# A change to a kernel

A Trainium2 kernel in Tile for eight cores. Each change is traced through the code before it is run; then its result is given, and at the end why.

## The inputs

From the reference program:

~~~python
kernel_name = 'mk_xattn_ffn_d1_seqx_r2_6a3d5d'
~~~

The reference program's inputs, by name, type and shape, before any split over the cores:

~~~text
x: bfloat16 [2, 2048, 512]
ctx_1024: bfloat16 [2, 128, 512]
L0_xattn_Wq: bfloat16 [512, 512]
L0_xattn_Wk: bfloat16 [512, 512]
L0_xattn_Wv: bfloat16 [512, 512]
L0_xattn_Wo: bfloat16 [512, 512]
L0_xattn_gq: bfloat16 [32]
L0_xattn_bq: bfloat16 [32]
L0_xattn_gk: bfloat16 [32]
L0_xattn_bk: bfloat16 [32]
L0_ffn_Win: bfloat16 [512, 64]
L0_ffn_bin_: bfloat16 [64]
L0_ffn_W1: bfloat16 [64, 16]
L0_ffn_b1: bfloat16 [64, 16]
L0_ffn_W2: bfloat16 [64, 16]
L0_ffn_b2: bfloat16 [64]
L0_ffn_Wout: bfloat16 [64, 512]
L0_ffn_bout: bfloat16 [512]
~~~

## The kernel

This version passes the check below.

~~~python
import concourse.bass as bass
import concourse.tile as tile
from concourse import mybir
from concourse.libnrt import PhysicalAddress
from concourse.replica_groups import get_dma_mask_from_physical, logical_to_physical_core_id
BF = mybir.dt.bfloat16
F32 = mybir.dt.float32
ACT = mybir.ActivationFunctionType
ALU = mybir.AluOpType
AX = mybir.AxisListType
ENG = mybir.EngineType
D = 512
H = 16
HD = 32
KV = 128
M = 64
NT = 4
EPS = 1e-5
SCALE = 1.0 / float(HD) ** 0.5
BOUND = 30.0
ORDER = (
    "cT cTe n10 consts na0 rl0 n11 rx0 k na1 ke n30 gp gpp g4 xT0 gc tm kc xTe0 gb q0 n12 n13 na2 na3 ksq kv "
    "tme qe0 fpp rl1 rx1 c0 fpe kln nm1 kex n32 n31 xT1 sq0 fpc xT2 xTe1 v0 xTe2 fpw ln0 q1 q2 ex0 n33 kn qe1 "
    "cb c1 qe2 qn0 ec kt xT3 kte sq1 xTe3 c2 sq2 v1 s0b s0a ln1 vv vx q3 e0a qe3 av0a ex1 v2 r0a e0b av0b ln2 "
    "ex2 o0a qn1 cs r0b s1b s1a c3 o0b e1a cse oT0 wi0 av1a oTe0 wo0 qn2 r1a o1a e1b av1b sq3 r1b v3 o1b s2b "
    "x2e0 bn0 ln3 s2a nT0 e2a nTe0 ba0 oT1 rsl0 oTe1 wi1 ex3 sg0 wo1 rsx0 e2b sb0 st0 fpool ste0 av2a bn1 h0 "
    "x2e1 ba1 nT1 nTe1 rsl1 qn3 rsx1 r2a s3b hh0 s3a o2a av2b sg1 g0 r2b sb1 o2b st1 gT0 fi0 f0 ste1 oT2 wi2 "
    "y0 h1 oTe2 hh1 wo2 bn2 e3b g1 e3a x2e2 ba2 fl gT1 av3a r3a av3b nT2 rsl2 nTe2 fi1 f1 rsx2 r3b y1 o3a sg2 "
    "o3b oT3a wi3 sb2 oTe3a oT3b st2 wo3a oTe3b ste2 wo3b x2e3b h2 hh2 x2e3a nT3b nT3a g2 nTe3b bn3 flp ba3 "
    "nTe3a fi2 gT2 flx rsl3 rsx3 sg3 f2 sb3 y2 fi3 st3 ste3 h3a h3b hh3a hh3b g3a g3b gT3 f3 y3a y3b"
).split()
ON_ACT = frozenset((
    "cTe ke xTe0 xTe2 xTe3 x2e0 ste0 x2e1 nTe1 sb1 gT0 y0 x2e2 gT1 nTe2 y1 oTe3a oTe3b x2e3b x2e3a nTe3b nTe3a "
    "sb3 y2 gT3 y3a"
).split())
ON_POOL = frozenset((
    "n32 n33 qn0 qn1 qn2 qn3"
).split())
HALVED = "3"
POST = "oT oTe wi wo x2e bn ba rsl rsx nT nTe sg sb st ste h hh g gT fi f y".split()
HEAT = {"": 4, "cT": 3}
def input_shard_spec():
    return {
        "x": ("core_a", ("core_b", "hbm"), None),
        "ctx_1024": ("core_a", None, None),
    }
def kernel(tc, ins, outs):
    nc = tc.nc
    out = outs[0]
    x = ins["x"]
    ctx = ins["ctx_1024"]
    xt_view = x[:, :, :].rearrange("b (p t) d -> p (b t) d", t=NT)
    out_view = out[:, :, :].rearrange("b (r p t) d -> p (b r) t d", t=NT, p=128)
    from contextlib import ExitStack
    with ExitStack() as es:
        const = es.enter_context(tc.tile_pool(name="const", bufs=1))
        work = es.enter_context(tc.tile_pool(name="work", bufs=NT))
        ps_s = es.enter_context(tc.tile_pool(name="ps_s", bufs=2, space=bass.MemoryType.PSUM))
        ps = es.enter_context(tc.tile_pool(name="ps", bufs=4, space=bass.MemoryType.PSUM))
        recvs = [const.tile([128, 8, NT, D], BF, name=f"recv{i}") for i in range(2)]
        ysends = [const.tile([128, NT, D], BF, name=f"ysend{i}") for i in range(2)]
        cc = es.enter_context(tc.collective(replica_groups=[list(range(8))], shared_outs=[r[:] for r in recvs],
                                         sems=4 * (NT + len(HALVED))))
        nc.scalar.preload_act_table_set("natural_log_exp_and_others")
        x_sb = const.tile([128, NT, D], BF, name="x_sb")
        c_sb = const.tile([128, D], BF, name="c_sb")
        wk = const.tile([128, 4, D], BF, name="wk")
        wq = const.tile([128, 4, D], BF, name="wq")
        wv = const.tile([128, 4, D], BF, name="wv")
        wo = const.tile([128, 4, D], BF, name="wo")
        win = const.tile([128, 4, M], BF, name="win")
        wout = const.tile([M + 1, D], BF, name="wout")
        gv = const.tile([HD, 3], BF, name="gv")
        fp = const.tile([M, 50], BF, name="fp")
        def wview(n):
            return ins[n][:, :].rearrange("(k p) n -> p k n", p=128)
        nc.sync.dma_start(c_sb[:], ctx[0, :, :])
        for t in range(2):
            nc.sync.dma_start(x_sb[:, t], xt_view[:, t])
        nc.sync.dma_start(wk[:], wview("L0_xattn_Wk"))
        for i, n in enumerate(("gq", "gk", "bq")):
            nc.sync.dma_start(gv[:, i:i + 1], ins["L0_xattn_" + n][:].unsqueeze(1))
        nc.sync.dma_start(wq[:], wview("L0_xattn_Wq"))
        for t in range(2, NT):
            nc.sync.dma_start(x_sb[:, t], xt_view[:, t])
        nc.sync.dma_start(wv[:], wview("L0_xattn_Wv"))
        nc.sync.dma_start(wo[:], wview("L0_xattn_Wo"))
        nc.sync.dma_start(win[:], wview("L0_ffn_Win"))
        nc.sync.dma_start(wout[0:M, :], ins["L0_ffn_Wout"][:, :])
        nc.sync.dma_start(wout[M:M + 1, :], ins["L0_ffn_bout"][:].unsqueeze(0))
        ident = const.tile([128, 128], BF, name="ident")
        blk = const.tile([128, 4, HD], BF, name="blk")
        dup = const.tile([M, 2, M], BF, name="dup")
        eye2 = const.tile([128, M], BF, name="eye2")
        mean = const.tile([128, 128], BF, name="mean")
        epst = const.tile([128, 1], F32, name="epst")
        gT4 = const.tile([M + 1, NT, 128], BF, name="gT4")
        nc.vector.memset(epst[:], EPS)
        nc.vector.memset(blk[:], 1.0 / HD)
        nc.vector.memset(mean[:], 1.0 / D)
        nc.vector.memset(gT4[M:M + 1, :, :], 1.0)
        with tc.manual_schedule(engines={ENG.Pool}):
            nc.gpsimd.memset(ident[:], 1.0)
            nc.gpsimd.affine_select(out=ident[:], in_=ident[:], pattern=[[-1, 128]], compare_op=ALU.is_equal,
                                    fill=0.0, base=0, channel_multiplier=1)
            nc.gpsimd.affine_select(out=blk[:], in_=blk[:], pattern=[[-HD, 4], [0, HD]], compare_op=ALU.is_ge,
                                    fill=0.0, base=0, channel_multiplier=1)
            nc.gpsimd.affine_select(out=blk[:], in_=blk[:], pattern=[[HD, 4], [0, HD]], compare_op=ALU.is_ge,
                                    fill=0.0, base=HD - 1, channel_multiplier=-1)
            nc.gpsimd.dma_start(fp[:, 0:16], ins["L0_ffn_W1"][:, :])
            nc.gpsimd.dma_start(fp[:, 16:32], ins["L0_ffn_b1"][:, :])
            nc.gpsimd.dma_start(fp[:, 32:48], ins["L0_ffn_W2"][:, :])
            nc.gpsimd.dma_start(fp[:, 48:49], ins["L0_ffn_bin_"][:].unsqueeze(1))
            nc.gpsimd.dma_start(fp[:, 49:50], ins["L0_ffn_b2"][:].unsqueeze(1))
            nc.gpsimd.tensor_copy(dup[:], ident[0:M, 0:M].unsqueeze(1).to_broadcast([M, 2, M]))
            nc.gpsimd.tensor_tensor(eye2[:], ident[:, 0:M], ident[:, M:2 * M], ALU.add)
        blk2 = blk[:].rearrange("p a b -> p (a b)")
        cen = const.tile([128, 128], BF, name="cen")
        zeros = const.tile([128, 512], BF, name="zeros")
        nc.vector.memset(zeros[:], 0.0)
        one = const.tile([HD, 1], BF, name="one")
        nc.vector.memset(one[:], 1.0)
        warm = ps_s.tile([128, 2, 4, 128], F32, name="warm", tag="s")
        def heat(n):
            for _ in range(n):
                nc.tensor.matmul(warm[:, 0].rearrange("p a b -> p (a b)"), zeros[:, 0:128], zeros[:],
                                 start=True, stop=True)
        rep = const.tile([HD, 4, HD], BF, name="rep")
        gp = const.tile([HD, 2], BF, name="gp")
        gsq = const.tile([HD, 2], F32, name="gsq")
        gfl = const.tile([HD, 2], BF, name="gfl")
        flag = const.tile([1, 1], mybir.dt.int32, name="flag")
        g4 = const.tile([128, 2], F32, name="g4")
        gc = const.tile([128, 128], BF, name="gc")
        tmat = const.tile([128, 128], BF, name="tmat")
        gbsel = const.tile([128, 4], BF, name="gbsel")
        cT = const.tile([128, 4, 128], BF, name="cT")
        kT = const.tile([128, 4, 128], BF, name="kT")
        kn = const.tile([128, 4, 128], BF, name="kn")
        kt = const.tile([128, 4, 128], BF, name="kt")
        ec = const.tile([128, H], F32, name="ec")
        vx = const.tile([128, H, HD + 1], BF, name="vx")
        pf = const.tile([128, 25], F32, name="pf")
        bb = const.tile([128, 8], F32, name="bb")
        w1e = const.tile([128, 8, 128], BF, name="w1e")
        nb1e = const.tile([128, 8, 128], BF, name="nb1e")
        w2sel = const.tile([128, 8, M], BF, name="w2sel")
        wb = const.tile([M, 16], F32, name="wb")
        gcon = const.tile([M, 1], F32, name="gcon")
        winc = const.tile([128, 4, M], BF, name="winc")
        mv1 = const.tile([128, NT, 2], F32, name="mv1")
        rs1 = const.tile([128, NT, 1], F32, name="rs1")
        nm1 = const.tile([128, NT, 1], F32, name="nm1")
        out_set = [0]
        P = {}
        S = {}
        def psum(n, shape, dt=F32):
            P[n] = ps.tile(shape, dt, name="p_" + n, tag="m")
            return P[n]
        def sbuf(n, t, shape, dt=BF):
            S[n + t] = work.tile(shape, dt, name=n)
            return S[n + t]
        def evac(n, dst, src):
            if n in ON_ACT:
                nc.scalar.copy(dst, src)
            else:
                nc.vector.tensor_copy(dst, src)
        def transposes(n, en, src, ks):
            mm = en in ON_ACT
            p = psum(n, [128, len(ks), 128], F32 if mm else BF)
            for z, k in enumerate(ks):
                blk_k = src[:, k * 128:(k + 1) * 128]
                if mm:
                    nc.tensor.matmul(p[:, z, :], blk_k, ident[:], start=True, stop=True)
                else:
                    nc.tensor.transpose(p[:, z, :], blk_k, ident[:])
        def proj_T(n, w, rhsT):
            p = psum(n, [128, 4, 128])
            for dt in range(4):
                for k in range(4):
                    nc.tensor.matmul(p[:, dt, :], w[:, k, dt * 128:(dt + 1) * 128], rhsT[:, k, :],
                                     start=(k == 0), stop=(k == 3))
        def rsqrt_eps(dst, tmp, var):
            nc.scalar.activation(tmp, var, ACT.Ln, bias=epst[0:var.shape[0], 0:1])
            nc.scalar.activation(dst, tmp, ACT.Exp, scale=-0.5)
        def consts():
            nc.vector.tensor_tensor(cen[:], ident[:], blk2, ALU.subtract)
            nc.vector.tensor_copy(rep[:], ident[0:HD, 0:HD].unsqueeze(1).to_broadcast([HD, 4, HD]))
        def gp_():
            nc.vector.tensor_tensor(gp[:, 0:1], gv[:, 0:1], gv[:, 1:2], ALU.mult)
            nc.vector.tensor_tensor(gp[:, 1:2], gv[:, 2:3], gv[:, 1:2], ALU.mult)
        def fl():
            nc.gpsimd.tensor_tensor(gsq[:], gp[:], gp[:], ALU.mult)
            nc.gpsimd.tensor_scalar(gfl[:], gsq[:], BOUND * BOUND / HD, None, ALU.is_gt)
        def flp():
            p = psum("flp", [1, 1])
            for z in range(2):
                nc.tensor.matmul(p[:], one[:], gfl[:, z:z + 1], start=(z == 0), stop=(z == 1))
        def flx():
            nc.vector.tensor_copy(flag[:], P["flp"][:])
        def gpp():
            nc.tensor.matmul(psum("gpp", [128, 2])[:], rep[:].rearrange("p a b -> p (a b)"), gp[:],
                             start=True, stop=True)
        def g4_():
            nc.vector.tensor_copy(g4[:], P["gpp"][:])
        def gc_():
            nc.vector.tensor_scalar(gc[:], cen[:], g4[:, 0:1], None, ALU.mult)
        def gb_():
            nc.vector.tensor_scalar(gbsel[:], blk[:, :, 0], g4[:, 1:2], float(HD), ALU.mult, ALU.mult)
        def tm():
            nc.tensor.matmul(psum("tm", [128, 128])[:], cen[:], gc[:], start=True, stop=True)
        def tme():
            nc.vector.tensor_copy(tmat[:], P["tm"][:])
        def cT_():
            transposes("cT", "cTe", c_sb, range(4))
        def cTe():
            evac("cTe", cT[:], P["cT"][:])
        def k_():
            proj_T("k", wk, cT)
        def ke():
            evac("ke", kT[:], P["k"][:])
        def kc():
            nc.tensor.matmul(psum("kc", [128, 4, 128])[:], cen[:], kT[:], start=True, stop=True)
        def ksq():
            nc.scalar.activation(sbuf("sq", "k", [128, 4, 128])[:], P["kc"][:], ACT.Square)
        def kv():
            nc.tensor.matmul(psum("kv", [128, 4, 128])[:], blk2, S["sqk"][:], start=True, stop=True)
        def kln():
            nc.scalar.activation(sbuf("lnv", "k", [128, 4, 128], F32)[:], P["kv"][:], ACT.Ln, bias=epst[:, 0:1])
        def kex():
            nc.scalar.activation(sbuf("rr", "k", [128, 4, 128])[:], S["lnvk"][:], ACT.Exp, scale=-0.5)
        def kn_():
            nc.vector.tensor_tensor(kn[:], P["kc"][:], S["rrk"][:], ALU.mult)
        def kt_():
            nc.tensor.matmul(psum("kt", [128, 4, 128])[:], tmat[:], kn[:], start=True, stop=True)
        def kte():
            evac("kte", kt[:], P["kt"][:])
        def cb():
            p = psum("cb", [128, H])
            for dt in range(4):
                nc.tensor.matmul(p[:, dt * 4:dt * 4 + 4], kn[:, dt, :], gbsel[:], start=True, stop=True)
        def ec_():
            nc.scalar.activation(ec[:], P["cb"][:], ACT.Exp, scale=SCALE)
        def vv():
            p = psum("vv", [128, H, HD])
            for k in range(4):
                nc.tensor.matmul(p[:].rearrange("p h d -> p (h d)"), cT[:, k, :], wv[:, k, :],
                                 start=(k == 0), stop=(k == 3))
        def vx_():
            nc.vector.tensor_tensor(vx[:, :, 0:HD], P["vv"][:], ec[:].unsqueeze(2).to_broadcast([128, H, HD]), ALU.mult)
            nc.vector.tensor_copy(vx[:, :, HD:HD + 1], ec[:].unsqueeze(2))
        def fpp():
            nc.tensor.matmul(psum("fpp", [128, 50])[:], dup[:].rearrange("p a b -> p (a b)"), fp[:],
                             start=True, stop=True)
        def fpe():
            p = P["fpp"]
            nc.vector.tensor_copy(pf[:, 24:25], p[:, 48:49])
            for jj in range(2):
                sl = slice(jj * M, (jj + 1) * M)
                nc.vector.tensor_copy(pf[sl, 0:24].rearrange("p (i j) -> p i j", i=3),
                                      p[sl, 0:48].rearrange("p (i j) -> p i j", i=3)[:, :, jj * 8:jj * 8 + 8])
        def fpw():
            nc.vector.scalar_tensor_tensor(bb[:], pf[:, 0:8], pf[:, 24:25], pf[:, 8:16], ALU.mult, ALU.add)
        def fpc():
            nc.vector.scalar_tensor_tensor(wb[:], fp[:, 0:16], pf[0:M, 24:25], fp[:, 16:32], ALU.mult, ALU.add)
            nc.vector.tensor_tensor(wb[:], wb[:], fp[:, 32:48], ALU.mult)
            nc.vector.tensor_reduce(gcon[:], wb[:], AX.X, ALU.add)
            nc.vector.tensor_tensor(gcon[:], gcon[:], fp[:, 49:50], ALU.add)
        def fpool():
            nc.gpsimd.tensor_copy(w1e[:], pf[:, 0:8].unsqueeze(2).to_broadcast([128, 8, 128]))
            nc.gpsimd.tensor_scalar(nb1e[:], bb[:].unsqueeze(2).to_broadcast([128, 8, 128]), -1.0, 0.0,
                                    ALU.mult, ALU.add)
            nc.gpsimd.tensor_tensor(w2sel[:], eye2[:].unsqueeze(1).to_broadcast([128, 8, M]),
                                    pf[:, 16:24].unsqueeze(2).to_broadcast([128, 8, M]), ALU.mult)
        def cs_():
            p = psum("cs", [128, M])
            for k in range(4):
                nc.tensor.matmul(p[:], mean[:], win[:, k, :], start=(k == 0), stop=(k == 3))
        def cse():
            nc.vector.tensor_tensor(winc[:], win[:], P["cs"][:].unsqueeze(1).to_broadcast([128, 4, M]), ALU.subtract)
        def n1(t, i):
            nc.vector.bn_stats(sbuf("l1st", t, [128, 6], F32)[:], x_sb[:, i, :])
        def na(t, i):
            nc.vector.bn_aggr(mv1[:, i, :], S["l1st" + t][:])
        def rl(t, i):
            j = 1 if i == 0 else NT
            nc.scalar.activation(rs1[:, i:j, :], mv1[:, i:j, 1:2], ACT.Ln, bias=epst[:, 0:1])
        def rx(t, i):
            j = 1 if i == 0 else NT
            nc.scalar.activation(rs1[:, i:j, :], rs1[:, i:j, :], ACT.Exp, scale=-0.5)
        def nm(t, i):
            nc.gpsimd.tensor_tensor(nm1[:, 1:NT, :], mv1[:, 1:NT, 0:1], rs1[:, 1:NT, :], ALU.mult)
            nc.gpsimd.tensor_scalar(nm1[:, 1:NT, :], nm1[:, 1:NT, :], -1.0, 0.0, ALU.mult, ALU.add)
        def n3(t, i):
            xh = sbuf("xh", t, [128, D])
            if "n3" + t in ON_POOL:
                nc.gpsimd.tensor_scalar(xh[:], x_sb[:, i, :], rs1[:, i, :], nm1[:, i, :], ALU.mult, ALU.add)
            else:
                nc.vector.tensor_scalar(xh[:], x_sb[:, i, :], mv1[:, i, 0:1], rs1[:, i, :], ALU.subtract, ALU.mult)
        def xT(t, i):
            transposes("xT" + t, "xTe" + t, S["xh" + t], range(4))
        def xTe(t, i):
            evac("xTe" + t, sbuf("xT", t, [128, 4, 128])[:], P["xT" + t][:])
        def q(t, i):
            proj_T("q" + t, wq, S["xT" + t])
        def qe(t, i):
            evac("qe" + t, sbuf("qT", t, [128, 4, 128])[:], P["q" + t][:])
        def c(t, i):
            nc.tensor.matmul(psum("c" + t, [128, 4, 128])[:], cen[:], S["qT" + t][:], start=True, stop=True)
        def sq(t, i):
            nc.scalar.activation(sbuf("sq", t, [128, 4, 128])[:], P["c" + t][:], ACT.Square)
        def v(t, i):
            nc.tensor.matmul(psum("v" + t, [128, 4, 128])[:], blk2, S["sq" + t][:], start=True, stop=True)
        def ln(t, i):
            nc.scalar.activation(sbuf("lnv", t, [128, 4, 128], F32)[:], P["v" + t][:], ACT.Ln, bias=epst[:, 0:1])
        def ex(t, i):
            nc.scalar.activation(sbuf("rr", t, [128, 4, 128])[:], S["lnv" + t][:], ACT.Exp, scale=-0.5)
        def qn(t, i):
            e_ = nc.gpsimd if "qn" + t in ON_POOL else nc.vector
            e_.tensor_tensor(sbuf("qn", t, [128, 4, 128])[:], S["qT" + t][:], S["rr" + t][:], ALU.mult)
        def s(t, i, h):
            if h == "b":
                return
            ps4 = [ps_s.tile([128, 2, 4, 128], F32, name="p_s", tag="s") for _ in "ab"]
            P["s" + t + "a"], P["s" + t + "b"] = ps4
            for dt in range(4):
                for r in range(4):
                    nc.tensor.matmul(ps4[r // 2][:, r % 2, dt, :], kt[r * HD:(r + 1) * HD, dt, :],
                                     S["qn" + t][r * HD:(r + 1) * HD, dt, :], start=True, stop=True)
        def e(t, i, h):
            nc.scalar.activation(sbuf("pr" + h, t, [128, 2, 4, 128])[:], P["s" + t + h][:], ACT.Exp, scale=SCALE)
        def av(t, i, h):
            p = psum("av" + t + h, [128, 2, 4, HD + 1])
            for rr in range(2):
                r = "ab".index(h) * 2 + rr
                for dt in range(4):
                    nc.tensor.matmul(p[:, rr, dt, :], S["pr" + h + t][:, rr, dt, :], vx[:, dt * 4 + r, :],
                                     start=True, stop=True)
        def r(t, i, h):
            nc.vector.reciprocal(sbuf("rd" + h, t, [128, 2, 4, 1], F32)[:], P["av" + t + h][:, :, :, HD:HD + 1])
        def o(t, i, h):
            if "o" + t not in S:
                sbuf("o", t, [128, H, HD])
            ov = S["o" + t][:].rearrange("p (a r) d -> p r a d", r=4)
            r0 = "ab".index(h) * 2
            nc.vector.tensor_tensor(ov[:, r0:r0 + 2], P["av" + t + h][:, :, :, 0:HD],
                                    S["rd" + h + t][:].to_broadcast([128, 2, 4, HD]), ALU.mult)
        def half(h, n):
            return range(n) if h is None else range("ab".index(h) * n // 2, ("ab".index(h) + 1) * n // 2)
        def cols(h):
            return slice(half(h, D)[0], half(h, D)[-1] + 1)
        def oT(t, i, h=None):
            n = t + (h or "")
            transposes("oT" + n, "oTe" + n, S["o" + t][:].rearrange("p h d -> p (h d)"), half(h, 4))
        def oTe(t, i, h=None):
            n = t + (h or "")
            evac("oTe" + n, sbuf("oT", n, [128, len(half(h, 4)), 128])[:], P["oT" + n][:])
        def wi(t, i):
            nc.tensor.matmul(psum("wo" + t, [128, D])[:], ident[:], x_sb[:, i, :], start=True, stop=False)
        def wo_(t, i, h=None):
            for z, k in enumerate(half(h, 4)):
                nc.tensor.matmul(P["wo" + t][:], S["oT" + t + (h or "")][:, z, :], wo[:, k, :], start=False, stop=(k == 3))
        def x2e(t, i, h=None):
            if "x2" + t not in S:
                sbuf("x2", t, [128, D])
            evac("x2e" + t + (h or ""), S["x2" + t][:, cols(h)], P["wo" + t][:, cols(h)])
        def bn(t, i):
            nc.vector.bn_stats(sbuf("l2st", t, [128, 6], F32)[:], P["wo" + t][:])
        def ba(t, i):
            nc.vector.bn_aggr(sbuf("mv", t, [128, 2], F32)[:], S["l2st" + t][:])
        def rsl(t, i):
            nc.scalar.activation(sbuf("rs", t, [128, 1], F32)[:], S["mv" + t][:, 1:2], ACT.Ln, bias=epst[:, 0:1])
        def rsx(t, i):
            nc.scalar.activation(S["rs" + t][:], S["rs" + t][:], ACT.Exp, scale=-0.5)
        def nT(t, i, h=None):
            n = t + (h or "")
            transposes("nT" + n, "nTe" + n, S["x2" + t], half(h, 4))
        def nTe(t, i, h=None):
            if "nT" + t not in S:
                sbuf("nT", t, [128, 4, 128])
            ks = half(h, 4)
            evac("nTe" + t + (h or ""), S["nT" + t][:, ks[0]:ks[-1] + 1, :], P["nT" + t + (h or "")][:])
        def sg(t, i):
            p = psum("sg" + t, [128, M])
            for k in range(4):
                nc.tensor.matmul(p[:], S["nT" + t][:, k, :], winc[:, k, :], start=(k == 0), stop=(k == 3))
        def sb(t, i):
            d = sbuf("sd", t, [128, 2, M])
            src = P["sg" + t][:].unsqueeze(1).to_broadcast([128, 2, M])
            if "sb" + t in ON_ACT:
                nc.scalar.activation(d[:], src, ACT.Copy, scale=S["rs" + t][:, 0:1])
            else:
                nc.vector.tensor_scalar(d[:], src, S["rs" + t][:, 0:1], None, ALU.mult)
        def st(t, i):
            nc.tensor.matmul(psum("st" + t, [128, 128])[:], S["sd" + t][:].rearrange("p a m -> p (a m)"),
                             ident[:], start=True, stop=True)
        def ste(t, i):
            evac("ste" + t, sbuf("sT", t, [128, 128])[:], P["st" + t][:])
        def h_(t, i, h=None):
            n = len(half(h, 8))
            j = slice(half(h, 8)[0], half(h, 8)[-1] + 1)
            nc.vector.tensor_tensor(sbuf("h", t + (h or ""), [128, n, 128])[:],
                                    S["sT" + t][:].unsqueeze(1).to_broadcast([128, n, 128]), w1e[:, j, :], ALU.mult)
        def hh(t, i, h=None):
            n = t + (h or "")
            j = slice(half(h, 8)[0], half(h, 8)[-1] + 1)
            nc.vector.tensor_tensor(S["h" + n][:], S["h" + n][:], nb1e[:, j, :], ALU.max)
        def g(t, i, h=None):
            if "g" + t not in P:
                psum("g" + t, [M, 128])
            for z, j in enumerate(half(h, 8)):
                nc.tensor.matmul(P["g" + t][:], w2sel[:, j, :], S["h" + t + (h or "")][:, z, :],
                                 start=(j == 0), stop=(j == 7))
        def gT_(t, i):
            if "gT" + t in ON_ACT:
                nc.scalar.activation(gT4[0:M, i, :], P["g" + t][:], ACT.Identity, bias=gcon[:, 0:1])
            else:
                nc.vector.tensor_scalar(gT4[0:M, i, :], P["g" + t][:], gcon[:, 0:1], None, ALU.add)
        def fi(t, i):
            nc.tensor.matmul(psum("f" + t, [128, D])[:], ident[:], S["x2" + t][:], start=True, stop=False)
        def f(t, i):
            nc.tensor.matmul(P["f" + t][:], gT4[:, i, :], wout[:], start=False, stop=True)
        def y(t, i, h=None):
            evac("y" + t + (h or ""), ysends[out_set[0]][:, i, cols(h)], P["f" + t][:, cols(h)])
        steps = dict(consts=consts, gp=gp_, fl=fl, flp=flp, flx=flx, gpp=gpp, g4=g4_, gc=gc_, gb=gb_, tm=tm, tme=tme, cT=cT_, cTe=cTe, k=k_,
                     ke=ke, kc=kc, ksq=ksq, kv=kv, kln=kln, kex=kex, kn=kn_, kt=kt_, kte=kte, cb=cb, ec=ec_, vv=vv,
                     vx=vx_, fpp=fpp, fpe=fpe, fpw=fpw, fpc=fpc, fpool=fpool, cs=cs_, cse=cse)
        tile_steps = dict(n1=n1, na=na, rl=rl, rx=rx, nm=nm, n3=n3, xT=xT, xTe=xTe, q=q, qe=qe, c=c, sq=sq, v=v, ln=ln,
                          ex=ex, qn=qn, s=s, e=e, av=av, r=r, o=o, oT=oT, oTe=oTe, wi=wi, wo=wo_, x2e=x2e, bn=bn,
                          ba=ba, rsl=rsl, rsx=rsx, nT=nT, nTe=nTe, sg=sg, sb=sb, st=st, ste=ste, h=h_, hh=hh, g=g,
                          gT=gT_, fi=fi, f=f, y=y)
        with tc.manual_schedule(engines={ENG.PE, ENG.Activation, ENG.DVE, ENG.Pool}):
            heat(HEAT[""])
            for name in ORDER:
                if name in steps:
                    steps[name]()
                elif name[-1] in "ab":
                    tile_steps[name[:-2]](name[-2], int(name[-2]), name[-1])
                else:
                    tile_steps[name[:-1]](name[-1], int(name[-1]))
                heat(HEAT.get(name, 0))
        def exchange(z0, pieces):
            recv, ysend = recvs[z0], ysends[z0]
            sems = cc.sems[z0 * 2 * (NT + len(HALVED)):]
            for arm in tc.SwitchCoreId([ENG.Pool, ENG.SP], n=256):
                lr = arm.logical % 8
                base = (arm.logical - lr) % 128
                def phys(rank):
                    return logical_to_physical_core_id(base + rank, arm.pa.node_id)
                def mask(rank):
                    return get_dma_mask_from_physical(phys(rank), phys(0))
                if lr == 0 and z0 == 0:
                    cc.wait_entry_barrier(synchronizes=[])
                for j, (t, c) in enumerate(pieces):
                    if lr == 0:
                        nc.sync.dma_start(out_view[:, 0, t, c], ysend[:, t, c])
                        for z, (lo, hi) in enumerate(((1, 4), (4, 8))):
                            inc = sum(bin(mask(o)).count("1") for o in range(lo, hi))
                            cc.wait_inc(sems[2 * j + z], inc, acquire=[recv[:, lo:hi, t, c]])
                            nc.sync.dma_start(out_view[:, lo:hi, t, c], recv[:, lo:hi, t, c])
                    else:
                        pa = PhysicalAddress.from_phys(phys(0), node_id=arm.pa.node_id)
                        cc.remote_dma(recv[:, lr, t, c], ysend[:, t, c], remote_sem=sems[2 * j + lr // 4],
                                      pid=pa.pnc, routing_id=pa.rid, dma_engine_mask=mask(lr))
        exchange(0, [(int(n[1]), cols(n[2:] or None)) for n in ORDER if n[0] == "y"])
        unsafe = nc.values_load(flag[0:1, 0:1], min_val=0, max_val=2 * HD)
        with tc.If(unsafe > 0):
            out_set[0] = 1
            gbB = const.tile([128, 128], BF, name="gbB")
            nc.vector.tensor_copy(gbB[:], g4[:, 1:2].to_broadcast([128, 128]))
            vv()
            nc.vector.tensor_copy(vx[:, :, 0:HD], P["vv"][:])
            for i in range(NT):
                t = str(i)
                sbuf("o", t, [128, H, HD])
                ov = S["o" + t][:].rearrange("p (a r) d -> p r a d", r=4)
                for r_ in range(4):
                    sm = psum("sm", [128, 4, 128])
                    rows = slice(r_ * HD, (r_ + 1) * HD)
                    for dt in range(4):
                        nc.tensor.matmul(sm[:, dt, :], S["qn" + t][rows, dt, :], kt[rows, dt, :], start=True, stop=False)
                        nc.tensor.matmul(sm[:, dt, :], gbB[rows, :], kn[rows, dt, :], start=False, stop=True)
                    mx = work.tile([128, 4, 1], F32, name="mx")
                    nc.vector.tensor_reduce(mx[:, :, 0], sm[:], AX.X, ALU.max)
                    sd_ = work.tile([128, 4, 128], F32, name="sd_")
                    nc.vector.tensor_tensor(sd_[:], sm[:], mx[:].to_broadcast([128, 4, 128]), ALU.subtract)
                    pm = work.tile([128, 4, 128], BF, name="pm")
                    nc.scalar.activation(pm[:], sd_[:], ACT.Exp, scale=SCALE)
                    den = work.tile([128, 4, 1], F32, name="den")
                    nc.vector.tensor_reduce(den[:, :, 0], pm[:], AX.X, ALU.add)
                    nc.vector.reciprocal(den[:], den[:])
                    pt = psum("pt", [128, 4, 128], BF)
                    for dt in range(4):
                        nc.tensor.transpose(pt[:, dt, :], pm[:, dt, :], ident[:])
                    pT = work.tile([128, 4, 128], BF, name="pT")
                    nc.vector.tensor_copy(pT[:], pt[:])
                    av_ = psum("avm", [128, 4, HD])
                    for dt in range(4):
                        nc.tensor.matmul(av_[:, dt, :], pT[:, dt, :], vx[:, dt * 4 + r_, 0:HD], start=True, stop=True)
                    nc.vector.tensor_tensor(ov[:, r_], av_[:], den[:].to_broadcast([128, 4, HD]), ALU.mult)
                for key in ("x2", "nT"):
                    S.pop(key + t)
                P.pop("g" + t)
                for name in POST:
                    tile_steps[name](t, i)
            exchange(1, [(i, cols(None)) for i in range(NT)])
~~~

## The check

Each version is built for the chip and then run in the instruction-level simulator with its race detector on. The run must end, and the outputs must be finite and agree with the reference within bounds. A version can fail by a data race, a semaphore race, a deadlock, NaN or inf, wrong values, a read of memory that it has not written, or a refusal by the build. The simulator fills memory that was never written with NaN and refuses most reads of bytes that still belong to an earlier tile. Tile gives a tile its slot at its first write; tiles of one tag take their slots in the order in which the code first writes them, while other ready work may be reordered; a deadlock over slots is found when the kernel is built.

## Change 1, to the kernel above

~~~diff
--- before.py
+++ after.py
@@ -19,22 +19,22 @@
 SCALE = 1.0 / float(HD) ** 0.5
 BOUND = 30.0
 ORDER = (
-    "cT cTe n10 consts na0 rl0 n11 rx0 k na1 ke n30 gp gpp g4 xT0 gc tm kc xTe0 gb q0 n12 n13 na2 na3 ksq kv "
-    "tme qe0 fpp rl1 rx1 c0 fpe kln nm1 kex n32 n31 xT1 sq0 fpc xT2 xTe1 v0 xTe2 fpw ln0 q1 q2 ex0 n33 kn qe1 "
-    "cb c1 qe2 qn0 ec kt xT3 kte sq1 xTe3 c2 sq2 v1 s0b s0a ln1 vv vx q3 e0a qe3 av0a ex1 v2 r0a e0b av0b ln2 "
-    "ex2 o0a qn1 cs r0b s1b s1a c3 o0b e1a cse oT0 wi0 av1a oTe0 wo0 qn2 r1a o1a e1b av1b sq3 r1b v3 o1b s2b "
-    "x2e0 bn0 ln3 s2a nT0 e2a nTe0 ba0 oT1 rsl0 oTe1 wi1 ex3 sg0 wo1 rsx0 e2b sb0 st0 fpool ste0 av2a bn1 h0 "
-    "x2e1 ba1 nT1 nTe1 rsl1 qn3 rsx1 r2a s3b hh0 s3a o2a av2b sg1 g0 r2b sb1 o2b st1 gT0 fi0 f0 ste1 oT2 wi2 "
-    "y0 h1 oTe2 hh1 wo2 bn2 e3b g1 e3a x2e2 ba2 fl gT1 av3a r3a av3b nT2 rsl2 nTe2 fi1 f1 rsx2 r3b y1 o3a sg2 "
-    "o3b oT3a wi3 sb2 oTe3a oT3b st2 wo3a oTe3b ste2 wo3b x2e3b h2 hh2 x2e3a nT3b nT3a g2 nTe3b bn3 flp ba3 "
-    "nTe3a fi2 gT2 flx rsl3 rsx3 sg3 f2 sb3 y2 fi3 st3 ste3 h3a h3b hh3a hh3b g3a g3b gT3 f3 y3a y3b"
+    "cT n10 cTe consts na0 rl0 n11 k na1 rx0 ke n30 gp gpp g4 xT0 gc gb n12 n13 xTe0 tm kc q0 na2 ksq na3 tme "
+    "rl1 qe0 kv rx1 kln nm1 kex n31 n33 c0 xT1 xT3 sq0 v0 xTe1 xTe3 kn kt q1 cb ln0 kte n32 ex0 qe1 qn0 q3 c1 "
+    "s0b s0a qe3 xT2 ec sq1 fpp xTe2 v1 e0b fpe ln1 fpw ex1 vv q2 vx qn1 c3 fl av0b s1b qe2 e0a s1a sq3 r0b "
+    "av0a o0b cs r0a c2 e1b sq2 o0a av1b cse r1b oT0 o1b v2 v3 e1a ln2 oTe0 wi0 av1a ex2 r1a wo0 ln3 o1a oT1 "
+    "qn2 s2b s2a oTe1 ex3 e2b fpool e2a wi1 wo1 av2b bn0 qn3 ba0 x2e0 nT0 bn1 r2b rsl0 s3b nTe0 s3a av2a ba1 "
+    "x2e1 sg0 rsx0 o2b e3a r2a sb0 e3b nT1 st0 av3a o2a nTe1 r3a oT2 ste0 o3a h0 wi2 av3b oTe2 rsl1 r3b rsx1 "
+    "sg1 hh0 wo2 sb1 st1 ste1 o3b x2e2 g0 oT3a bn2 fi0 gT0 nT2 ba2 oTe3a f0 oT3b h1 y0 rsl2 hh1 wi3 wo3a nTe2 "
+    "rsx2 oTe3b sg2 wo3b bn3 sb2 g1 x2e3b x2e3a st2 fi1 gT1 ste2 nT3b ba3 h2 f1 nTe3b y1 nT3a flp flx fi2 "
+    "nTe3a rsl3 fi3 sg3 hh2 fpc rsx3 g2 sb3 st3 gT2 ste3 h3a f2 y2 h3b hh3a g3a hh3b g3b gT3 f3 y3b y3a"
 ).split()
 ON_ACT = frozenset((
-    "cTe ke xTe0 xTe2 xTe3 x2e0 ste0 x2e1 nTe1 sb1 gT0 y0 x2e2 gT1 nTe2 y1 oTe3a oTe3b x2e3b x2e3a nTe3b nTe3a "
-    "sb3 y2 gT3 y3a"
+    "cTe ke xTe0 xTe1 xTe3 x2e1 oTe2 sb1 ste1 x2e2 gT0 oTe3a nTe2 oTe3b sb2 x2e3b x2e3a gT1 nTe3b y1 nTe3a sb3 "
+    "ste3 y2 gT3 y3b"
 ).split())
 ON_POOL = frozenset((
-    "n32 n33 qn0 qn1 qn2 qn3"
+    "n32 qn3"
 ).split())
 HALVED = "3"
 POST = "oT oTe wi wo x2e bn ba rsl rsx nT nTe sg sb st ste h hh g gT fi f y".split()
@@ -60,7 +60,7 @@
         recvs = [const.tile([128, 8, NT, D], BF, name=f"recv{i}") for i in range(2)]
         ysends = [const.tile([128, NT, D], BF, name=f"ysend{i}") for i in range(2)]
         cc = es.enter_context(tc.collective(replica_groups=[list(range(8))], shared_outs=[r[:] for r in recvs],
-                                         sems=4 * (NT + len(HALVED))))
+                                         sems=2 * NT + 2))
         nc.scalar.preload_act_table_set("natural_log_exp_and_others")
         x_sb = const.tile([128, NT, D], BF, name="x_sb")
         c_sb = const.tile([128, D], BF, name="c_sb")
@@ -441,7 +441,6 @@
                 heat(HEAT.get(name, 0))
         def exchange(z0, pieces):
             recv, ysend = recvs[z0], ysends[z0]
-            sems = cc.sems[z0 * 2 * (NT + len(HALVED)):]
             for arm in tc.SwitchCoreId([ENG.Pool, ENG.SP], n=256):
                 lr = arm.logical % 8
                 base = (arm.logical - lr) % 128
@@ -451,18 +450,19 @@
                     return get_dma_mask_from_physical(phys(rank), phys(0))
                 if lr == 0 and z0 == 0:
                     cc.wait_entry_barrier(synchronizes=[])
-                for j, (t, c) in enumerate(pieces):
+                for j, t in enumerate(pieces):
+                    sems = cc.sems[2 * (z0 * NT + j):]
                     if lr == 0:
-                        nc.sync.dma_start(out_view[:, 0, t, c], ysend[:, t, c])
+                        nc.sync.dma_start(out_view[:, 0, t], ysend[:, t])
                         for z, (lo, hi) in enumerate(((1, 4), (4, 8))):
                             inc = sum(bin(mask(o)).count("1") for o in range(lo, hi))
-                            cc.wait_inc(sems[2 * j + z], inc, acquire=[recv[:, lo:hi, t, c]])
-                            nc.sync.dma_start(out_view[:, lo:hi, t, c], recv[:, lo:hi, t, c])
+                            cc.wait_inc(sems[z], inc, acquire=[recv[:, lo:hi, t]])
+                            nc.sync.dma_start(out_view[:, lo:hi, t], recv[:, lo:hi, t])
                     else:
                         pa = PhysicalAddress.from_phys(phys(0), node_id=arm.pa.node_id)
-                        cc.remote_dma(recv[:, lr, t, c], ysend[:, t, c], remote_sem=sems[2 * j + lr // 4],
+                        cc.remote_dma(recv[:, lr, t], ysend[:, t], remote_sem=sems[lr // 4],
                                       pid=pa.pnc, routing_id=pa.rid, dma_engine_mask=mask(lr))
-        exchange(0, [(int(n[1]), cols(n[2:] or None)) for n in ORDER if n[0] == "y"])
+        exchange(0, list(dict.fromkeys(int(n[1]) for n in ORDER if n[0] == "y")))
         unsafe = nc.values_load(flag[0:1, 0:1], min_val=0, max_val=2 * HD)
         with tc.If(unsafe > 0):
             out_set[0] = 1
@@ -503,4 +503,4 @@
                 P.pop("g" + t)
                 for name in POST:
                     tile_steps[name](t, i)
-            exchange(1, [(i, cols(None)) for i in range(NT)])
+            exchange(1, [slice(0, NT)])
~~~

### Trace

1. The diff, hunk by hunk.
 - `ORDER`: the steps are re-sequenced. This touches PSUM tags "m" (4 slots of one bank) and "s" (2 slots of two banks), and all the named constants made by one step and read by another.
 - `ON_ACT` and `ON_POOL`: several evacuations change engine. `n33`, `qn0`, `qn1` and `qn2` move from Pool to DVE.
 - `sems`: the count goes from 4*(4+1) = 20 to 2*4+2 = 10.
 - `exchange`: the piece becomes `t` alone, so the column index is dropped, and the semaphore base becomes `2 * (z0 * NT + j)`.
 - The calls: the first list is de-duplicated tiles; the second is `[slice(0, NT)]`.

2. Do ten semaphores suffice? For z0=0 the pieces come from y0, y1, y2, y3b, y3a. The names give 0,1,2,3,3, and `dict.fromkeys` leaves 0,1,2,3. With j=0..3 the bases are 0,2,4,6, using 0..7. For z0=1 there is one piece, j=0, with base 2*(4+0)=8, using 8 and 9. The receiver waits `sems[z]` and the sender names `sems[lr // 4]`: ranks 1..3 use index 0 and ranks 4..7 index 1, matching `(1, 4), (4, 8)`. Each index is used for one piece only, so the counts do not mix.

3. Do the new shapes agree? With t an integer, `recv[:, lr, t]` and `ysend[:, t]` are both [128,512], and `out_view[:, lo:hi, t]` matches `recv[:, lo:hi, t]` at [128,3,512] or [128,4,512]. With the slice, both are [128,n,4,512]. For tile 3, `ysend[:, 3]` needs both y3b and y3a; both stand in `ORDER`, ahead of the exchange. The exchange closes.

4. Do the "m" slots fit? Early trips: `cT` is freed by cTe, `k` by ke, gpp by g4, xT0 by xTe0. Then tm, kc, q0 are live (3); tme and qe0 free two. kv is freed by kln. c0, xT1, xT3 join kc, making 4; v0 then needs c0's slot, which `sq0`, traced before it on ACT, frees.

5. Middle trips: v0, kt, q1, cb make 4; ln0, kte and qe1 free three before q3 and c1. Later av2a, nT1, st0, av3a make 4; o2a and nTe1 precede oT2. Near the end f1 and f2, flp and nT3a are drained by y1, flx and nTe3a, which wait on nothing allocated after them. No cycle appears. For tag "s", `warm` is last used after cT, s0a takes two slots, e0b and e0a free them before s1a, and later pairs behave alike.

6. Do the statistics arrive in time? `rl1` reads `mv1[:, i:j, 1:2]` for 1:4; na1, na2, na3 all precede it. rx1 precedes nm1, n31 and n33, and nm1 precedes n32, the one remaining Pool normalisation. That holds.

7. Are the moved operands legal? Moving `qn0`..`qn2` to DVE gives a tensor_tensor over two bf16 SBUF tiles starting at partition 0. `n33` on DVE reads `mv1` and `rs1`, both F32. `sb2` on ACT takes `ACT.Copy` from PSUM with a [128,1] F32 scale in SBUF, as `sb1` already did. These are legal.

8. Are the shared constants written before their first reader in the new sequence?
 - `ec` before `vx`, and `vx` before `av0b`: yes.
 - `fpe`, then `fpw`, then `fpool`, before `h0`: yes, so `w1e`, `nb1e` and `w2sel` exist.
 - `cs`, `cse` before `sg0`: yes.
 - `fl` before `flp`, and that before `flx`: yes.
 - `gcon`: only `fpc` writes it, with `nc.vector.tensor_reduce(gcon[:], wb[:], AX.X, ALU.add)` and the following add. Where is `fpc`?

9. `fpc` formerly stood on the second line of `ORDER`, after `sq0`. Now it occurs once, on the last line: "nTe3a rsl3 fi3 sg3 hh2 fpc rsx3 g2 sb3 st3 gT2". The readers are `gT0` (sixth line), `gT1` (seventh), `gT2` and `gT3` (last). For t="0", `gT0` is in the new `ON_ACT`, so it issues `nc.scalar.activation(gT4[0:M, i, :], P["g" + t][:], ACT.Identity, bias=gcon[:, 0:1])`. At that trip no traced line has written `gcon`.

10. Could dependency tracking pull `fpc` ahead of `gT0`? Dependencies come from access order as the code issues it. `fpc` coming after a reader gives at most a write-after-read edge, which keeps it behind `gT0` and `gT1`. The surrounding `tc.manual_schedule` names Activation and DVE, which fits issue order being kept. Is there another initialiser, such as a memset on `gcon`? The memsets cover `epst`, `blk`, `mean`, `gT4[M:M + 1]`, `ident`, `zeros` and `one`; `gcon` is only declared.

11. Consequence: `gT0` reads a [64,1] bias from a tile with no first write, hence no slot given yet. If the read is carried out at all, the bytes are NaN fill or another tile's; the NaN would enter `gT4[0:64, 0, :]` and then f0, y0 and the output. The first event is the unwritten read itself. gT2 and gT3, after `fpc`, are sound.

12. Weighing: the exchange, semaphores, slots and operand changes close. The `gcon` read before `fpc` is fixed by the code's order on all schedules and comes before any output. The forecast is a failure by reading never-written memory at `gT0`; NaN in the output would be its later symptom.

Verdict before the run: it reads memory that it has not written, or goes out of bounds (chance of passing: 3 in 100).

### Result

The version read memory that it had not written, or went out of bounds.

~~~text
concourse.bass_interp.WorkerFailure: Worker process crashed during simulation: 1 (exit code 1), 2 (exit code 1), 3 (exit code 1), 4 (exit code 1), 5 (exit code 1), 6 (exit code 1), 7 (exit code 1), 8 (exit code 1)
Worker 1 raised RuntimeError: Attempt to read data for sbuf tensor gcon_191 (id: 51) accessed memory that's uninitialized
(The other workers' errors are in this exception's `raised`, and on stderr.)
~~~

## Trying a fix

Steps 8 to 11 of the trace already found this: `gcon_191` is the SBUF tile `gcon`, which `gT0` takes as its bias while `fpc`, its only writer, stands later in `ORDER`. A repair has to issue `fpc` after `fpe` and ahead of `gT0`; beside `fpool` both hold.

~~~diff
--- before.py
+++ after.py
@@ -24,9 +24,9 @@
     "s0b s0a qe3 xT2 ec sq1 fpp xTe2 v1 e0b fpe ln1 fpw ex1 vv q2 vx qn1 c3 fl av0b s1b qe2 e0a s1a sq3 r0b "
     "av0a o0b cs r0a c2 e1b sq2 o0a av1b cse r1b oT0 o1b v2 v3 e1a ln2 oTe0 wi0 av1a ex2 r1a wo0 ln3 o1a oT1 "
-    "qn2 s2b s2a oTe1 ex3 e2b fpool e2a wi1 wo1 av2b bn0 qn3 ba0 x2e0 nT0 bn1 r2b rsl0 s3b nTe0 s3a av2a ba1 "
+    "qn2 s2b s2a oTe1 ex3 e2b fpool fpc e2a wi1 wo1 av2b bn0 qn3 ba0 x2e0 nT0 bn1 r2b rsl0 s3b nTe0 s3a av2a ba1 "
     "x2e1 sg0 rsx0 o2b e3a r2a sb0 e3b nT1 st0 av3a o2a nTe1 r3a oT2 ste0 o3a h0 wi2 av3b oTe2 rsl1 r3b rsx1 "
     "sg1 hh0 wo2 sb1 st1 ste1 o3b x2e2 g0 oT3a bn2 fi0 gT0 nT2 ba2 oTe3a f0 oT3b h1 y0 rsl2 hh1 wi3 wo3a nTe2 "
     "rsx2 oTe3b sg2 wo3b bn3 sb2 g1 x2e3b x2e3a st2 fi1 gT1 ste2 nT3b ba3 h2 f1 nTe3b y1 nT3a flp flx fi2 "
-    "nTe3a rsl3 fi3 sg3 hh2 fpc rsx3 g2 sb3 st3 gT2 ste3 h3a f2 y2 h3b hh3a g3a hh3b g3b gT3 f3 y3b y3a"
+    "nTe3a rsl3 fi3 sg3 hh2 rsx3 g2 sb3 st3 gT2 ste3 h3a f2 y2 h3b hh3a g3a hh3b g3b gT3 f3 y3b y3a"
 ).split()
 ON_ACT = frozenset((
~~~

`fpc` now follows `fpe`, which writes `pf`, and precedes all four readers of `gcon`. It allocates no PSUM tile, so the slots stay as they were: a recount of tag "m" in code order never needs a fifth live tile, and each pair of tag "s" is freed before the next. Every other step has its inputs written earlier. The remaining risk is a second fault in the merged exchange, whose ten semaphores and shapes recount correctly. Chance of passing: 93 in 100.

The patched version passed the check.

The run confirms that `gcon` now has its writer before its readers, and that no second fault stood behind it in the check; the patched version was not run on a chip. The patch cures the fault, since the reads by `gT0` and `gT1` get a producer; those by `gT2` and `gT3` already had one. It gives up only the late place of `fpc` in the new `ORDER`. No other constant tile in the printed lines needs the same move.

## Why change 1 failed

A dependency follows the order in which accesses are traced, so outside a run-time loop a writer traced after a reader cannot feed it. The simulator's stop bears this out. Before the change, the early place of `fpc` in `ORDER` protected the bias reads; no memset stood behind it.

A chip would be harmed: by the code, ScalarE would add whatever bytes lay there to the rows `gT4[0:M, 0, :]` and `gT4[0:M, 1, :]`, which feed `f0` and `f1` and then `y0` and `y1`. Unless those bytes happened to hold the right values, the result would be wrong, and nothing in the kernel's code would report it (not run).

The trace in hindsight. The forecast was right. Step 9 decided it, with step 10 ruling out another writer. Step 9 is false on places: "`gT0` (sixth line), `gT1` (seventh)". The new `ORDER` has nine lines; `gT0` is on the seventh and `gT1` on the eighth, and both still precede `fpc`. Step 5 is false where it says "f1 and f2, flp and nT3a are drained by y1, flx and nTe3a": `f2` is drained by `y2`, which waits on `gT2` and so on `g2`, allocated after `fi2`. Four slots still hold `f2`, `f3`, `sg3` and `g2`, and the patched version, which leaves these allocations in the same order, was built and passed. The result settles the doubt in step 11 whether the read is carried out: the simulator stops there.

To carry over. When a step list is re-sequenced, check for each constant tile that the step writing it stands before the earliest step reading it, including a tile used only as a bias operand.
